# A change to a kernel

A Trainium2 kernel in raw Bass. Each change is traced through the code before it is run; then its result is given, and at the end why.

## The inputs

From the reference program:

~~~python
kernel_name = 'mk_flamingo_gated_d1_seqx_r4_d9e327'
~~~

The reference program's inputs, by name, type and shape:

~~~text
x: float32 [16, 512, 256]
ctx_512: float32 [16, 64, 128]
g_xattn: float32 [1]
g_ffn: float32 [1]
L0_xattn_Wk: float32 [256, 256]
L0_xattn_bk: float32 [256]
L0_xattn_Wq: float32 [256, 256]
L0_xattn_bq: float32 [256]
L0_xattn_Wv: float32 [256, 256]
L0_xattn_bv: float32 [256]
L0_xattn_Wck: float32 [128, 256]
L0_xattn_bck: float32 [256]
L0_xattn_Wcq: float32 [256, 256]
L0_xattn_bcq: float32 [256]
L0_xattn_Wcv: float32 [128, 256]
L0_xattn_bcv: float32 [256]
L0_xattn_Wp: float32 [256, 256]
L0_xattn_bp: float32 [256]
L0_ffn_router_w: float32 [256, 16]
L0_ffn_router_bias: float32 [16]
L0_ffn_expert_gate_w: float32 [15, 256, 128]
L0_ffn_expert_up_w: float32 [15, 256, 128]
L0_ffn_expert_down_w: float32 [15, 128, 256]
L0_ffn_conv_w: float32 [128, 256, 3]
L0_ffn_shared_up_w: float32 [256, 128]
L0_ffn_shared_down_w: float32 [128, 256]
~~~

## The kernel

This version passes the check below. Parts that the changes do not touch are left out, as marked.

~~~python
from contextlib import ExitStack
import concourse.bass as bass
from concourse import mybir
ALU = mybir.AluOpType
ACT = mybir.ActivationFunctionType
F32 = mybir.dt.float32
BF16 = mybir.dt.bfloat16
I32 = mybir.dt.int32
U32 = mybir.dt.uint32
AX = mybir.AxisListType.X
P = 128
HEAD_GROUP = 4
# ... lines 13 to 33 left out
    def upto(self, kind, b, name):
        return self.start(kind, b) + self.names(kind).index(name) + 1
    def slot(self, kind, name, ring):
        before = self.start(kind, 1) - self.credit
# ... lines 38 to 51 left out
def attention_phase(nc, x, ctx, g_xattn, W, x1s, g_ffn, router_w, router_bias, turned, rows, keep, ffn, scratch, out):
    B, T, C = x.shape
    TC, CC = ctx.shape[1:]
    H, D = 16, C // 16
    E, N = router_w.shape[1], B * T
# ... lines 57 to 65 left out
    GROUP = [("X", 0), ("X", 1), ("A", 0), ("B", 0), ("A", 1), ("B", 1), ("C", 0),
# ... lines 67 to 69 left out
    NST = 2 * len(GROUP)
# ... lines 71 to 110 left out
        for table, on in ((PREV_UNITS, prev), (CUR_UNITS, cur), (NEXT_UNITS, nxt)):
# ... lines 112 to 138 left out
    LB = B - 1
    def NEXT_START(b):
        return VU.start("last" if b == B - 1 else "post" if b == B else "mid", b)
    SU, VU = Events(scalar_units, LB), Events(vector_units, LB)
# ... lines 143 to 153 left out
    with ExitStack() as st:
        def sb(name, shape, dt=F32):
            return st.enter_context(nc.sbuf_tensor(name, shape, dt))
        def sem(name):
            return st.enter_context(nc.semaphore(name))
# ... lines 159 to 174 left out
        gate = sb("gate", [P, 1])
# ... lines 176 to 183 left out
        xn = sb("xn", [P, QT, C])
# ... lines 185 to 211 left out
        before, ones = sb("before", [P, P], BF16), sb("ones", [P, P], BF16)
# ... lines 213 to 232 left out
        weights_in = sem("weights_in")
# ... lines 234 to 240 left out
        vector_drained = sem("vector_drained")
# ... lines 242 to 282 left out
        experts = ExpertStage(nc, st, ffn, scratch, keep, N, memory)
        flat_parts = parts[:, :, :].rearrange("p s t -> p (s t)").bitcast(F32)
        memory = dict(inputs=[flat.rearrange("p (k t) -> p k t", k=KC) for flat in (
# ... lines 286 to 293 left out
                      got=[pt[g][:, :, :].rearrange("p a b -> p (a b)") for g in range(2)], ident=ident, gate=gate2,
# ... lines 295 to 297 left out
        combine = CombineStage(nc, st, x1s, ffn, scratch, keep, out, experts, memory)
        block = st.enter_context(nc.Block())
        def over_batches(eng, body, skip=()):
            if "pro" not in skip:
                body("pro", 0)
            body("first", 0)
            for b in range(1, B - 1):
                body("mid", b)
            body("last", B - 1)
            body("post", B)
        @block.sync
        def _(sp):
# ... lines 310 to 323 left out
            def read_stack(kind, b, c, pair, width=2):
# ... lines 325 to 327 left out
                if kind != "pro":
                    sp.wait_ge(scalar_filled, SU.upto(kind, b, ("st", c, LAST_OF_PAIR[pair])))
                heads = slice(2 * pair, 2 * pair + width)
# ... lines 331 to 341 left out
            def max_rows(kind, b, c, g):
                heads = slice(HEAD_GROUP * g, HEAD_GROUP * (g + 1))
                sp.wait_ge(vector_drained, VU.upto(kind, b, ("mT", c, g)))
# ... lines 345 to 349 left out
            wnat = {"q": W["Wq"], "cq": W["Wcq"], "k": W["Wk"]}
            for n, w in wnat.items():
                sp.dma_start(raw[n], w.rearrange("(k p) c -> p k c", p=P)).then_inc(first_in, 16)
            sp.dma_start(raw_ck, W["Wck"]).then_inc(first_in, 16)
            for i, n in enumerate(("bq", "bcq", "bk", "bck")):
                sp.dma_start(bias_rows[2 * i:2 * i + 2, :], W[n].rearrange("(c p) -> c p", p=P)).then_inc(first_in, 16)
            load_ctx(0)
            sp.dma_start(wv[:, :, :], W["Wv"].rearrange("(k p) c -> p k c", p=P)).then_inc(weights_in, 16)
            sp.dma_start(wcv[:, :], W["Wcv"]).then_inc(weights_in, 16)
            sp.dma_start(gate[:, :], g_xattn.partition_broadcast(P)).then_inc(weights_in, 16)
            sp.dma_start(wp[:, :, :], W["Wp"].rearrange("(k p) c -> p k c", p=P)).then_inc(weights_in, 16)
            for c in range(KC):
                for t in range(QT):
                    sp.dma_start(bv[:, c, t, :], W["bv"][c * P:(c + 1) * P].partition_broadcast(P)).then_inc(weights_in, 16)
            sp.dma_start(bcv[:, :], W["bcv"].partition_broadcast(P)).then_inc(weights_in, 16)
            sp.dma_start(bpg[:, :], W["bp"].partition_broadcast(P)).then_inc(weights_in, 16)
            sp.wait_ge(xn_ready, 1)
            load_x(1)
            sp.wait_ge(scalar_filled, SU.upto("pro", 0, ("xT", QT - 1)))
# ... lines 369 to 375 left out
            experts.write_spare(sp)
            def body(kind, b):
                prev, cur, nxt = PARTS[kind]
                if cur:
                    max_rows(kind, b, 0, 1)
                if kind == "last":
                    sp.wait_ge(vector_drained, VU.upto(kind, b, ("v", 1)))
                    sp.wait_ge(xn_ready, B + 1)
                    sp.wait_ge(scr_written, 16 * KC * B)
                    sp.wait_ge(turned_saved, 16 * combine.AHEAD)
                    combine.load_weights(sp)
                    for n in range(combine.AHEAD):
                        combine.load_xT(sp, n)
                if nxt:
                    write_parts(kind, b, 0)
                if kind == "pro":
                    for pair in (0, 2):
                        read_stack(kind, b, 0, pair, width=HEAD_GROUP)
                elif nxt:
                    for pair in (0, 1):
                        read_stack(kind, b, 0, pair)
                if kind == "post":
                    sp.wait_ge(vector_drained, VU.upto(kind, b, ("wp", QT - 1)))
                    sp.dma_start(x1s[b - 1].rearrange("(p t) c -> p t c", t=QT), xr[:, :, :]).then_inc(x1_stored, 16)
                    sp.wait_ge(vector_drained, VU.upto(kind, b, ("rT", QT - 1)))
                    sp.dma_start(turned[b - 1], xT2[:, :, :].rearrange("p k t -> p (k t)")).then_inc(turned_saved, 16)
                if cur:
                    max_rows(kind, b, 1, 0)
                if nxt and cur:
                    for pair in range(2, HU // 2):
# ... lines 406 to 411 stand in the diff
                    read_stack(kind, b, 1, 0, width=HEAD_GROUP)
                    max_rows(kind, b, 0, 0)
                    read_stack(kind, b, 1, 2, width=HEAD_GROUP)
                elif nxt:
                    for pair in range(HU // 2):
                        if pair == 2:
                            max_rows(kind, b, 0, 0)
                        read_stack(kind, b, 1, pair)
            body("pro", 0)
            body("first", 0)
            for b in range(1, B - 1):
# ... lines 423 to 431 stand in the diff
            sp.wait_ge(scattered, 16 * 2 * QT * B)
            experts.sync(sp, combine.early_loads)
            combine.sync(sp)
        @block.gpsimd
        def _(pool):
            def rstd_of(n):
                pool.wait_ge(mv_ready, n)
                pool.sem_inc(passed, 1)
                pool.tensor_scalar(rstd[:, :], mv[:, :, 1], EPS, None, ALU.add).then_inc(rstd_step, 1)
# ... lines 441 to 470 left out
            pool.memset(experts.tail[:, :], 0.0).then_inc(route_pool, 1)
            pool.iota(keep["starts"][:, :], pattern=[[bucket(N), E]], base=0, channel_multiplier=0,
                      allow_small_or_imprecise_dtypes=True).then_inc(route_pool, 1)
            experts.gpsimd_setup(pool)
# ... lines 475 to 477 left out
            pool.iota(experts.tail[:, C:C + experts.NTAILS].bitcast(I32), pattern=[[P, experts.NTAILS]], base=first_unused(N, E - 1),
                      channel_multiplier=1).then_inc(route_pool, 1)
            SCATTERS = {(0, 0): (2, 3), (0, 1): (4, 5), (1, 0): (6, 7), (1, 1): (0, 1)}
            def route_rstd(b):
                pool.wait_ge(mv2_ready, b)
                pool.sem_inc(passed, 1)
                pool.tensor_scalar(rstd2[:, :], mv2[:, :, 1], EPS, None, ALU.add).then_inc(rstd2_step, 1)
# ... lines 485 to 515 left out
            def split_max(kind, b, c, g):
                n = MSPLIT.upto(kind, b, (c, g))
                pool.wait_ge(vector_drained, VU.start(kind, b) - (0 if kind == "first" else 2) if (c, g) == (0, 1) else
                             VU.upto(kind, b, ("sm", c, LAST_SM[g])))
                if c == 1:
                    pool.wait_ge(vector_filled, VU.upto(kind, b, ("mT", 0, 1)))
                elif g == 0 and PARTS[kind][1]:
                    pool.wait_ge(vector_filled, VU.upto(kind, b, ("mT", 1, 1)))
# ... lines 524 to 534 left out
            def mask_group(kind, b, c, g):
                for k, name in enumerate(GROUP):
# ... lines 537 to 545 left out
                    pool.wait_ge(scalar_drained, SU.upto(kind, b, ("st", c, len(GROUP) * g + k)))
# ... lines 547 to 555 left out
            def add_cross(kind, b, c, g):
                pool.wait_ge(vector_drained, VU.upto(kind, b, ("tU", c, g, "s")) if (c, g) != (1, 0) else NEXT_START(b + 1))
                h = HU * c + HEAD_GROUP * g
                dst = y[:, :, h:h + HEAD_GROUP, :]
                pool.tensor_tensor(dst, dst, yc[g][:, :, :, :], ALU.add).then_inc(y_added, 1)
# ... lines 561 to 563 left out
            def body(kind, b):
                prev, cur, nxt = PARTS[kind]
                if cur:
                    split_max(kind, b, 0, 1)
                if kind == "post":
                    for i in SCATTERS[0, 0]:
                        scatter(b - 1, i)
                if prev:
                    add_cross(kind, b - 1, 1, 0)
                    add_cross(kind, b, 1, 1)
                    pool.wait_ge(xr_in, b * 16)
                    for t in range(QT):
                        last = pool.tensor_tensor(xr[:, t, :], xr[:, t, :], bpg[:, :], ALU.add)
                    last.then_inc(xres_ready, 1)
                    if kind == "post":
                        for i in SCATTERS[0, 1] + SCATTERS[1, 0]:
                            scatter(b - 1, i)
                if nxt and cur:
                    low_parts(kind, b, 0)
                if cur:
                    mask_group(kind, b, 0, 0)
                if prev:
                    route_rstd(b)
                if cur:
                    split_max(kind, b, 1, 0)
                    mask_group(kind, b, 0, 1)
                    split_max(kind, b, 1, 1)
                    add_cross(kind, b, 0, 0)
                if nxt and cur:
                    low_parts(kind, b, 1)
                if nxt and not cur:
                    rstd_of(2)
                    split_max(kind, b, 0, 0)
                if cur:
                    mask_group(kind, b, 1, 0)
                    add_cross(kind, b, 0, 1)
                    if nxt:
                        split_max(kind, b, 0, 0)
                    mask_group(kind, b, 1, 1)
                elif prev:
                    for i in SCATTERS[1, 1]:
                        scatter(b, i)
# ... lines 606 to 612 left out
            pool.wait_ge(experts.yo_padded, 1)
            experts.gpsimd(pool)
        @block.scalar
        def _(act):
            def gates():
                act.wait_ge(weights_in, 16 * NW)
                act.activation(gate[:, :], gate[:, :], ACT.Tanh).then_inc(gate_ready, 1)
# ... lines 620 to 623 left out
            def transposed(kind, b):
                for t in range(QT):
                    act.wait_ge(scalar_filled, SU.upto(kind, b, ("xT", t)))
# ... lines 627 to 631 left out
            def projected(kind, b, c):
# ... lines 633 to 635 left out
                for i, cols in enumerate(COLS):
                    act.wait_ge(scalar_filled, SU.upto(kind, b, ("proj", c, i)))
                    act.activation(q32[:, cols], bank(kind, ("proj", c, i))[:, 0:cols.stop - cols.start], ACT.Identity,
                                   bias=bias[:, 2 * i + c:2 * i + c + 1]).then_inc(scalar_drained, 1)
                    act.wait_ge(scalar_drained, SU.upto(kind, b, ("proj", c, i)))
# ... lines 641 to 648 left out
            def unnormalised(kind, b, w, c, g):
                if c == 1:
                    act.wait_ge(vector_filled, VU.upto(kind, b, ("tU", 0, g, w)))
                elif g == 0:
                    act.wait_ge(vector_filled, VU.start(kind, b))
                elif PARTS[kind][0]:
                    act.wait_ge(vector_filled, VU.upto(kind, b, ("tU", 1, 1, w)))
# ... lines 656 to 660 left out
            def next_rows(kind, b):
                act.wait_ge(xn_ready, LN.upto(kind, b, 0))
                act.dma_start(xt[:, :, :], x[min(b + 2, B - 1)].rearrange("(t p) c -> p t c", p=P)).then_inc(x_in, 16)
                if b + 2 < B:
                    act.wait_ge(scalar_filled, SU.upto(kind, b, ("xT", QT - 1)))
                    for i in range(2):
                        act.dma_start(ctile[i * TC:(i + 1) * TC, :], ctx[b + 2]).then_inc(ctx_in, 16)
            def finished_rows(kind, b, c, k):
                if (c, k) == (0, 14):
                    act.wait_ge(vector_drained, VU.upto(kind, b, ("wp", QT - 1)))
                    act.dma_start(x1s[b - 1].rearrange("(p t) c -> p t c", t=QT), xr[:, :, :]).then_inc(x1_stored, 16)
                elif (c, k) == (1, 3):
                    act.wait_ge(vector_drained, VU.upto(kind, b, ("rT", QT - 1)))
# ... lines 674 to 677 left out
            def exponentials(kind, b, c, k):
# ... lines 679 to 681 left out
                act.wait_ge(scalar_filled, SU.upto(kind, b, ("st", c, k)))
                dst = ct[g][:, name[1], :] if name[0] == "X" else pt[g][:, PT_SLOT[name], :]
                act.activation(dst, bank(kind, ("st", c, k))[:, :], ACT.Exp, scale=SCALE).then_inc(scalar_drained, 1)
            def body(kind, b):
# ... lines 686 to 732 left out
        def _(dve):
# ... lines 734 to 747 left out
            def rest_placed():
                dve.wait_ge(weights_in, 16 * NW)
                dve.wait_ge(gate_ready, 1)
                dve.tensor_scalar(wp[:, :, :], wp[:, :, :], gate[:, 0:1], None, ALU.mult).then_inc(setup_vec, 1)
                dve.tensor_scalar(bpg[:, :], bpg[:, :], gate[:, 0:1], None, ALU.mult).then_inc(y_added, 4)
# ... lines 753 to 762 left out
            def filled(kind, b, name):
                dve.wait_ge(vector_filled, VU.upto(kind, b, name))
# ... lines 765 to 787 left out
            def values(kind, b, c):
# ... lines 789 to 791 left out
                dve.tensor_tensor(vst[:, :, c, :, 0:D], ps[:, :].rearrange("p (t h d) -> p t h d", t=QT, d=D),
                                  bv[:, c, :, :].rearrange("p t (h d) -> p t h d", d=D), ALU.add).then_inc(vector_drained, 1)
            def cross_values(kind, b, c):
# ... lines 795 to 801 left out
                last.then_inc(vector_drained, 1)
# ... lines 803 to 809 left out
            def route_step_of(kind, b, what):
                bc = [P, QT, E]
                if what[0] == "stats":
                    t = what[1]
                    dve.wait_ge(vector_drained, VU.upto(kind, b, ("wp", t)))
# ... lines 815 to 832 left out
                elif what[0] == "rT":
# ... lines 834 to 837 left out
                    dve.tensor_copy(xT2[:, :, t * P:(t + 1) * P],
                                    ps[:, 0:KC * P].rearrange("p (k t) -> p k t", k=KC)).then_inc(vector_drained, 1)
                elif what[0] == "rl":
                    ps = filled(kind, b, what)
                    dve.tensor_tensor(logit[:, :, :], ps[:, 0:QT * E].rearrange("p (t e) -> p t e", e=E), rb[:, :, :],
                                      ALU.add).then_inc(vector_drained, 1)
                elif what == "max":
                    dve.wait_ge(vector_drained, VU.upto(kind, b, ("rl",)))
# ... lines 846 to 882 left out
                elif what == "both":
                    linked(b)
                    dve.tensor_tensor(both[:, :, :], hot[:, 0, :, :], hot[:, 1, :, :], ALU.add).then_inc(hot_ready, 1)
# ... lines 886 to 891 left out
                elif what[0] == "rk":
# ... lines 893 to 898 left out
                    dve.tensor_tensor(running[:, :], running[:, :], ps[:, QT * E:(QT + 1) * E],
                                      ALU.add).then_inc(vector_drained, 1)
# ... lines 901 to 903 left out
                elif what == "at":
                    linked(b)
                    dve.wait_ge(vector_drained, VU.upto(kind, b, ("rk",)))
# ... lines 907 to 928 left out
            def next_rows():
# ... lines 930 to 932 left out
                dve.wait_ge(scalar_filled, SU.upto("pro", 0, ("xT", QT - 1)))
                for t in range(QT):
                    ln_apply(2, t)
            def beside(kind, b, c, k):
                if PARTS[kind][1] and PARTS[kind][2]:
# ... lines 938 to 942 left out
                    if (c, k) in LN_ROWS:
                        if LN_ROWS[c, k] == 0:
                            dve.wait_ge(scalar_filled, SU.upto(kind, b, ("xT", QT - 1)))
# ... lines 946 to 965 left out
            def maxima(kind, b, c, ks):
                for k in ks:
# ... lines 968 to 976 left out
                    dve.tensor_reduce(dst, src, axis=AX, op=ALU.max, negate=True).then_inc(vector_drained, 1)
            def max_transposed(kind, b, c, g):
                ps = filled(kind, b, ("mT", c, g))
                dve.tensor_copy(mT[c][g][:, :], ps[:, :].bitcast(BF16)[0:3 * HU, 0:T]).then_inc(vector_drained, 1)
            def normalise(kind, b, c, g, w):
# ... lines 982 to 989 left out
                dve.tensor_tensor(dst, ps[:, :, :, 0:D], recip[w][:, :, :].unsqueeze(3).to_broadcast([P, QT, HEAD_GROUP, D]),
                                  ALU.mult).then_inc(vector_drained, 1)
            def output_transposed(kind, b, k):
                ps = filled(kind, b, ("yT", k))
                dve.tensor_copy(yT[:, k, :], ps[:, :]).then_inc(vector_drained, 1)
            def output_rows(kind, b, t):
# ... lines 996 to 998 left out
                dve.tensor_tensor(xr[:, t, :], ps[:, 0:C], xr[:, t, :], ALU.add).then_inc(vector_drained, 1)
            def body(kind, b):
                prev, cur, nxt = PARTS[kind]
                if cur:
                    values(kind, b, 1)
                    cross_values(kind, b, 1)
                if kind == "pro":
                    for t in range(QT):
                        ln_stats(1, t)
                    ln_aggregate(1)
                if prev:
                    for w in ("x", "s"):
                        normalise(kind, b, 1, 1, w)
                if kind == "pro":
                    for t in range(QT):
                        ln_apply(1, t)
                    weights_placed()
                for c in range(KC):
                    for i in range(4):
                        if i < 3 and (cur if c == 0 else nxt) and kind != "pro":
                            maxima(kind, b, 1 - c, (2 * i, 2 * i + 1))
                        if nxt:
                            subtract_part(kind, b, c, i)
                        if kind == "pro" and i > 0:
                            low_part(kind, b, c, i - 1)
                    if kind == "pro":
                        low_part(kind, b, c, 3)
                        if c == 0:
                            rest_placed()
                            next_rows()
                        else:
                            maxima(kind, b, 0, range(SM_PRE))
                    for k in range(NST):
                        beside(kind, b, c, k)
                    if cur:
                        for w in ("x", "s"):
                            normalise(kind, b, c, 0, w)
            over_batches(dve, body)
# ... lines 1037 to 1046 stand in the diff
            experts.vector(dve)
            combine.vector(dve)
        @block.tensor
        def _(pe):
# ... lines 1051 to 1060 left out
            def claim_s(kind, b, name):
                n = SU.upto(kind, b, name) - RING
                if kind != "pro" or n > 0:
                    pe.wait_ge(scalar_drained, n)
                return banks_s[SU.slot(kind, name, RING)]
            def claim_v(kind, b, name):
                n = VU.upto(kind, b, name) - RING
                if kind != "pro" or n > 0:
                    pe.wait_ge(vector_drained, n)
                return banks_v[(VU.upto(kind, b, name) - 1) % RING]
# ... lines 1071 to 1114 left out
            def score_unit(kind, b, c, k):
                g, (what, j) = k // len(GROUP), GROUP[k % len(GROUP)]
                ps = claim_s(kind, b, ("st", c, k))
# ... lines 1118 to 1157 left out
            def pv_cross_products(kind, b, c, g):
                pe.wait_ge(pv_drained, PV.upto(kind, b, ("x", c, g)) - 2)
                pe.wait_ge(scalar_drained, SU.upto(kind, b, ("st", c, len(GROUP) * g + 1)))
# ... lines 1161 to 1181 left out
            def route_unit(kind, b, name):
# ... lines 1183 to 1188 left out
                elif name[0] == "rl":
                    pe.wait_ge(vector_drained, VU.upto(kind, b, ("rT", QT - 1)))
# ... lines 1191 to 1211 left out
            def output_projection(kind, b, t):
                if t == 0:
                    pe.wait_ge(vector_drained, VU.upto(kind, b, ("yT", KC - 1)))
# ... lines 1215 to 1237 left out
            def shared_units(c, k):
                if (c, k) == (0, 0):
                    pe.wait_ge(scalar_drained, SU.upto("last", LB, ("st", KC - 1, NST - 1)))
                    pe.wait_ge(pv_drained, PV.upto("last", LB, ("s", KC - 1, 1)))
                    combine.conv_turned(pe)
                if (c, k) == (0, 3):
                    pe.wait_ge(combine.conv_ready, KC)
                if (c, k) == (0, 8):
# ... lines 1246 to 1256 stand in the diff
                    pe.wait_ge(m_in[c][0], 16 * (b + 1))
                    pe.wait_ge(vector_drained, VU.start(kind, b))
                for k in range(NST):
                    if cur:
                        if k == len(GROUP):
# ... lines 1262 to 1272 left out
                    if kind == "post":
# ... lines 1274 to 1283 left out
            def body(kind, b):
                prev, cur, nxt = PARTS[kind]
                if cur:
                    value_products(kind, b, 1)
                    cross_value_products(kind, b, 1)
                if nxt:
                    transpose_inputs(kind, b)
                if prev:
                    for w in ("x", "s"):
                        transpose_sums(kind, b, 1, 1, w)
                if kind == "pro":
                    weights_placed()
                if nxt:
                    pe.wait_ge(scalar_drained, SU.upto(kind, b, ("xT", QT - 1)))
                for c in range(KC):
                    for i in range(4):
                        if nxt:
                            projections(kind, b, c, (i,))
                        if (c, i) == (1, 0) and cur and nxt:
                            transpose_sums(kind, b, 0, 0, "s")
                        if i < 3 and (cur if c == 0 else nxt) and kind != "pro":
                            for k in (2 * i, 2 * i + 1):
                                max_unit(kind, b, 1 - c, k)
                    if kind == "pro" and c == 1:
                        rest_placed()
                        for k in range(SM_PRE):
                            max_unit(kind, b, 0, k)
                    main(kind, b, c)
# ... lines 1312 to 1317 stand in the diff
            experts.tensor(pe, combine.h_ready)
            combine.tensor(pe)
LANES = 8
ROW = 264
def expert_tiles(N, ER):
    return (2 * N + ER * (P - 1)) // P
def bucket(N):
    return N + P
def first_result(N, ER):
    return ER * bucket(N) + LANES * P
def first_unused(N, ER):
    return first_result(N, ER) + 2 * N
class ExpertStage:
# ... lines 1331 to 1333 left out
    def __init__(self, nc, st, W, sc, keep, N, memory):
        ER, C, I = W["expert_gate_w"].shape
        KC, RING = C // P, self.RING
        NT = expert_tiles(N, ER)
        NB = (NT + P - 1) // P
        self.W, self.memory, self.keep = W, memory, keep
        self.N, self.ER, self.E, self.C, self.I, self.KC, self.NT, self.NB = N, ER, ER + 1, C, I, KC, NT, NB
        self.NSTEPS = NT + self.DOWN_LAG
        self.rows = sc["rows"]
        self.SPARE = ER * bucket(N)
        E = ER + 1
        def sb(name, shape, dt=F32):
            return st.enter_context(nc.sbuf_tensor(name, shape, dt))
        def sem(name):
            return st.enter_context(nc.semaphore(name))
# ... lines 1349 to 1356 left out
        weights = self.flat[:, 0:ER * self.ALLW].rearrange("p (e w) -> p e w", e=ER)
        self.wgu = weights[:, :, 0:KC * 2 * I].rearrange("p e (k m i) -> p e k m i", k=KC, m=2)
        self.wd = weights[:, :, KC * 2 * I:]
# ... lines 1360 to 1369 left out
        self.ge, self.jumps = sb("ge", [P, NB, ER]), sb("jumps", [P, NB, ER])
# ... lines 1371 to 1375 left out
        self.NTAILS = ER + LANES
# ... lines 1377 to 1379 left out
        self.weights_in, self.pool_setup = sem("c_weights"), sem("c_pool")
# ... lines 1381 to 1384 left out
        self.x_in = [sem(f"xg_in{r}") for r in range(self.XLANES)]
        self.xT_filled, self.xT_drained = sem("cxT_filled"), sem("cxT_drained")
        self.gu_filled, self.silu_ready, self.h_ready = sem("cgu_filled"), sem("silu_ready"), sem("ch_ready")
# ... lines 1388 to 1399 stand in the diff
                         self.tail[:, self.ER + n:self.ER + n + ROW]).then_inc(self.tails_in, 16)
    def write_tails(self, sp, experts):
        sp.wait_ge(self.tails_ready, 1)
        for e in experts:
            row = sp.value_load(self.tails_i[0:1, e:e + 1], min_val=0, max_val=self.SPARE - P)
            sp.dma_start(self.rows[bass.ds(row, P), :], self.tail[:, e:e + ROW]).then_inc(self.tails_in, 16)
# ... lines 1406 to 1434 left out
    def scalar(self, act):
        RING, NT, GU_LAG = self.RING, self.NT, self.GU_LAG
# ... lines 1437 to 1452 left out
    def vector_table(self, dve):
        n = [0]
        def link(ins):
            n[0] += 1
            ins.then_inc(self.table_step, 1)
            dve.wait_ge(self.table_step, n[0])
        E, ER, NB, NT = self.E, self.ER, self.NB, self.NT
        running, starts = self.memory["running"][:, :], self.keep["starts"][:, :]
        tiles, tiles_i, ends, num, jump = self.tiles, self.tiles_i, self.ends, self.num, self.jump
        ge, jumps, expert, offset, place = self.ge, self.jumps, self.expert, self.offset, self.place
        dve.wait_ge(self.pool_setup, 2)
        dve.tensor_copy(num[:, :], self.num_i[:, :])
        link(dve.tensor_scalar(tiles_i[:, 0:NB], self.num_i[:, :], LANES - 1, None, ALU.bitwise_and))
        dve.tensor_scalar(self.spare[:, :], tiles_i[:, 0:NB], float(P), float(self.SPARE), ALU.mult, ALU.add)
        link(dve.tensor_tensor(tiles[:, :], running, starts, ALU.subtract))
        link(dve.tensor_scalar(tiles[:, :], tiles[:, :], float(P - 1), None, ALU.add))
        link(dve.tensor_copy(tiles_i[:, :], tiles[:, :]))
        link(dve.tensor_scalar(tiles_i[:, :], tiles_i[:, :], 7, None, ALU.logical_shift_right))
        link(dve.tensor_copy(tiles[:, :], tiles_i[:, :]))
        link(dve.tensor_copy(ends[0][:, :], tiles[:, :]))
        src = 0
        for d in (1, 2, 4, 8):
            dve.tensor_copy(ends[1 - src][:, 0:d], ends[src][:, 0:d])
            link(dve.tensor_tensor(ends[1 - src][:, d:E], ends[src][:, d:E], ends[src][:, 0:E - d], ALU.add))
            src = 1 - src
        assert src == 0
        link(dve.scalar_tensor_tensor(out=jump[:, :], in0=tiles[:, :], scalar=-float(P), in1=jump[:, :], op0=ALU.mult, op1=ALU.add))
        dve.tensor_scalar(jump[:, ER - 1:ER], jump[:, ER - 1:ER], float(LANES * P), None, ALU.add)
        bc = [P, NB, ER]
        link(dve.tensor_tensor(ge[:, :, :], num[:, :].unsqueeze(2).to_broadcast(bc),
                               ends[0][:, 0:ER].unsqueeze(1).to_broadcast(bc), ALU.is_ge))
        dve.tensor_reduce(expert[:, :], ge[:, :, :], axis=AX, op=ALU.add)
        link(dve.tensor_tensor(jumps[:, :, :], ge[:, :, :], jump[:, 0:ER].unsqueeze(1).to_broadcast(bc), ALU.mult))
        dve.tensor_scalar(expert[:, :], expert[:, :], float(ER - 1), None, ALU.min)
        link(dve.tensor_reduce(offset[:, :], jumps[:, :, :], axis=AX, op=ALU.add))
        dve.tensor_scalar(place[:, 1, :], expert[:, :], float(self.ALLW), None, ALU.mult)
        link(dve.scalar_tensor_tensor(out=offset[:, :], in0=num[:, :], scalar=float(P), in1=offset[:, :],
                                      op0=ALU.mult, op1=ALU.add))
        dve.tensor_tensor(place[:, 0, :], offset[:, :], self.spare[:, :], ALU.min).then_inc(self.place_ready, 1)
    def vector_turned(self, dve):
        NB, NT, turned = self.NB, self.NT, self.memory["bank_table"]
        dve.wait_ge(self.place_turned, 1)
        dve.tensor_copy(self.rows_i[:, :], turned[0:1, 0:NT]).then_inc(self.rows_ready, 1)
        dve.tensor_copy(self.table[:, :], turned[0:1, NB * P:NB * P + NT]).then_inc(self.table_ready, 1)
    def stage(self, dve, i):
        at = dve.value_load(self.table[0:1, i:i + 1], min_val=0, max_val=(self.ER - 1) * self.ALLW)
        if i >= self.RING:
            dve.wait_ge(self.gu_filled, i - self.RING + 1)
        dve.tensor_copy(self.staged[i % self.RING].rearrange("p k m i -> p (k m i)"),
                        self.flat[:, bass.ds(at, self.KC * 2 * self.I)]).then_inc(self.weights_staged, 1)
    def vector_first(self, dve):
# ... lines 1504 to 1510 stand in the diff
        RING, NT, GU_LAG, DOWN_LAG = self.RING, self.NT, self.GU_LAG, self.DOWN_LAG
        psGU, psY = self.memory["banks_gu"], self.memory["banks_y"]
        for j in range(self.NSTEPS):
# ... lines 1514 to 1516 left out
            if 0 <= i < NT:
# ... lines 1518 to 1520 left out
                dve.tensor_tensor(self.hT[i % RING], self.sg[i % RING], psGU[i % RING][:, P:2 * P], ALU.mult).then_inc(self.h_ready, 1)
# ... lines 1522 to 1532 left out
                last = pe.transpose(turned[0:1, (q * NB + t) * P:(q * NB + t + 1) * P], self.place[:, q, t:t + 1], ident[:, :])
        last.then_inc(self.place_turned, 1)
    def tensor(self, pe, hidden_ready):
# ... lines 1536 to 1542 stand in the diff
        at = down_rows(0)
        for j in range(self.NSTEPS):
            if j < NT:
                if j >= 2:
# ... lines 1547 to 1574 left out
class CombineStage:
    AHEAD = 4
    def __init__(self, nc, st, x1s, W, sc, keep, out, experts, memory):
        B, T, C = out.shape
        QT, KC = T // P, C // P
        I = W["shared_up_w"].shape[1]
        TAPS = W["conv_w"].shape[2]
        PAD = TAPS - 1
        self.x1s, self.W, self.keep, self.out, self.experts = x1s, W, keep, out, experts
        self.rows_turned = sc["turned"]
        R0 = first_result(B * T, experts.ER)
        self.results = sc["rows"][R0:R0 + 2 * B * T, :].rearrange("(b p m) w -> b p m w", p=P, m=2 * QT)
        self.B, self.T, self.C, self.QT, self.KC, self.I, self.TAPS, self.PAD = B, T, C, QT, KC, I, TAPS, PAD
        def sb(name, shape, dt=F32):
            return st.enter_context(nc.sbuf_tensor(name, shape, dt))
        def sem(name):
            return st.enter_context(nc.semaphore(name))
        self.psT, self.psD = memory["banks_t"], memory["banks_d"]
        self.hole_banks, self.loop_banks = memory["hole_banks"], memory["loop_banks"]
        self.at, self.xT = memory["sums"], memory["inputs"]
        self.th, self.h = memory["tanh"], [memory["hidden"][:, i, :] for i in range(self.AHEAD)]
# ... lines 1596 to 1598 left out
        self.down = memory["dense"][:, KC * I:KC * I + C]
        self.got = [memory["got"][i // 2][:, i % 2 * 2 * QT * C:(i % 2 + 1) * 2 * QT * C]
                    .rearrange("p (m t c) -> p m t c", m=2, t=QT) for i in range(4)]
        self.ident, self.gate = memory["ident"], memory["gate"]
        self.w = [sb(f"wt{i}", [P, 2, QT]) for i in range(4)]
        self.loaded, self.conv_ready = sem("d_loaded"), sem("d_conv_ready")
        self.pe_setup = sem("d_pe_setup")
        self.x1_in = [sem(f"d_x1_in{i}") for i in range(4)]
        self.xT_in = [sem(f"d_xT_in{i}") for i in range(4)]
        self.got_in = [sem(f"got_in{i}") for i in range(4)]
# ... lines 1609 to 1618 stand in the diff
        sp.dma_start(self.conv_raw, self.W["conv_w"]).then_inc(self.loaded, 16)
        sp.dma_start(self.up, self.W["shared_up_w"].rearrange("(k p) i -> p k i", p=P)).then_inc(self.loaded, 16)
        sp.dma_start(self.down, self.W["shared_down_w"]).then_inc(self.loaded, 16)
    def load_xT(self, sp, b):
        sp.dma_start(self.xT[b % 4].rearrange("p k t -> p (k t)"), self.rows_turned[b]).then_inc(self.xT_in[b % 4], 16)
    def load_x1(self, sp, b):
        sp.dma_start(self.at[b % 4], self.x1s[b].rearrange("(p t) c -> p t c", t=self.QT)).then_inc(self.x1_in[b % 4], 16)
    def load_got(self, sp, b):
        sp.dma_start(self.got[b % 4].rearrange("p m t c -> p (m t) c"), self.results[b][:, :, 0:self.C]).then_inc(self.got_in[b % 4], 16)
    def early_loads(self, sp, i):
        n, rest = divmod(i - 16, 4)
# ... lines 1630 to 1635 stand in the diff
        B, NT = self.B, self.experts.NT
        for r in range(LANES):
            sp.wait_ge(self.experts.y_saved[r], 16 * ((NT - r + LANES - 1) // LANES))
        for b in range(4):
            self.load_got(sp, b)
        for b in range(B):
            if b + 8 < B:
                sp.wait_ge(self.u_filled, b + 5)
                self.load_xT(sp, b + 8)
            if b + 4 < B:
# ... lines 1646 to 1656 stand in the diff
                self.load_x1(sp, b + 3)
        for r in range(4):
            sp.wait_ge(self.saved[r], 16 * (B // 4 + (r == (B - 1) % 4)))
    def scalar_setup(self, act):
# ... lines 1661 to 1664 left out
    def tanh(self, act, n):
        if n >= 1:
            act.wait_ge(self.silu_ready, n)
        act.wait_ge(self.g_filled, n + 1)
# ... lines 1669 to 1676 stand in the diff
            self.tanh(act, n)
    def gated(self, dve, n, banks, slot):
        psG, psU = banks
        h = self.h[slot]
        dve.wait_ge(self.tanh_ready, n + 1)
        dve.scalar_tensor_tensor(out=h, in0=self.th, scalar=1.0, in1=psG[:, :],
                                 op0=ALU.add, op1=ALU.mult).then_inc(self.silu_ready, 1)
        dve.wait_ge(self.silu_ready, n + 1)
        dve.wait_ge(self.u_filled, n + 1)
# ... lines 1686 to 1692 stand in the diff
        dve.tensor_copy(self.w[r][:, :, :], self.keep["weight"][:, bass.ds(b * 2, 2), :]).then_inc(self.weights_ready, 1)
    def vector(self, dve):
        QT = self.QT
        def term(b, r, m):
            for t in range(QT):
                last = dve.scalar_tensor_tensor(out=self.at[r][:, t, :], in0=self.got[r][:, m, t, :],
# ... lines 1699 to 1730 stand in the diff
                self.weights_of(dve, b + 3, (b + 3) % 4)
    def conv_turned(self, pe):
        pe.wait_ge(self.loaded, 16 * self.NL)
# ... lines 1734 to 1738 left out
    def gate_products(self, pe, n, r, psG):
        KC, TAPS, T, PAD, xT = self.KC, self.TAPS, self.T, self.PAD, self.xT[r]
        pe.wait_ge(self.xT_in[r], self.landed(n, r))
# ... lines 1742 to 1746 left out
        last.then_inc(self.g_filled, 1)
# ... lines 1748 to 1751 left out
        last.then_inc(self.u_filled, 1)
    def hole_gate(self, pe, n):
        if n >= 2:
# ... lines 1755 to 1766 stand in the diff
                                     self.down, start=True, stop=True)
                last.then_inc(self.down_filled, 1)
        def body(b, r):
            n = b + self.AHEAD
            pe.wait_ge(self.h_ready, n - 1)
            self.gate_products(pe, n, r, self.loop_banks[r % 2][0])
            self.up_products(pe, n, r, self.loop_banks[r % 2][1])
            down(b, r)
        pe.wait_ge(self.experts.xT_drained, NT)
        pe.wait_ge(self.experts.h_ready, NT)
        pe.wait_ge(self.experts.y_drained, NT)
        with pe.Fori(0, (self.B - self.AHEAD) // 4) as i:
            for r in range(4):
                body(4 * i + r, r)
        for b in range(self.B - self.AHEAD, self.B):
            down(b, b % 4)
def flamingo_gated_block(nc, x, ctx_512, g_xattn, g_ffn, Wk, bk, Wq, bq, Wv, bv, Wck, bck, Wcq, bcq, Wcv, bcv, Wp, bp,
                         router_w, router_bias, expert_gate_w, expert_up_w, expert_down_w, conv_w, shared_up_w,
                         shared_down_w, out):
    B, T, C = x.shape
    N, QT, E = B * T, T // P, router_w.shape[1]
    attention = dict(Wk=Wk, bk=bk, Wq=Wq, bq=bq, Wv=Wv, bv=bv, Wck=Wck, bck=bck, Wcq=Wcq, bcq=bcq, Wcv=Wcv, bcv=bcv,
                     Wp=Wp, bp=bp)
    ffn = dict(router_w=router_w, router_bias=router_bias, expert_gate_w=expert_gate_w, expert_up_w=expert_up_w,
               expert_down_w=expert_down_w, conv_w=conv_w, shared_up_w=shared_up_w, shared_down_w=shared_down_w)
    def dram(name, shape, dt=F32):
        return nc.dram_tensor(name, shape, dt, kind="Internal").ap()
# ... lines 1794 to 1797 left out
    with ExitStack() as st:
        keep = dict(weight=st.enter_context(nc.sbuf_tensor("keep_weight", [P, B * 2, QT], F32)),
                    starts=st.enter_context(nc.sbuf_tensor("keep_starts", [P, E], F32)))
# ... lines 1801 to 1824 left out
~~~

## The check

Each version is built for the chip and then run in the instruction-level simulator with its race detector on. The run must end, and the outputs must be finite and agree with the reference within bounds. A version can fail by a data race, a semaphore race, a deadlock, NaN or inf, wrong values, a read of memory that it has not written, or a refusal by the build. The simulator fills memory that was never written with NaN and refuses most reads of bytes that still belong to an earlier tile.

## Change 1, to the kernel above

~~~diff
--- before.py
+++ after.py
@@ -406,6 +406,11 @@
                         read_stack(kind, b, 0, pair)
                 if cur:
                     max_rows(kind, b, 1, 1)
+                if kind == "last":
+                    sp.wait_ge(scalar_filled, SU.upto(kind, b, ("st", 0, NST - 1)))
+                    experts.load_weights(sp, 0)
+                    sp.wait_ge(scalar_filled, SU.upto(kind, b, ("st", 1, len(GROUP) - 1)))
+                    experts.load_weights(sp, 1)
                 if nxt:
                     write_parts(kind, b, 1)
                 if kind == "pro":
@@ -423,9 +428,9 @@
                 body("mid", b)
             body("last", B - 1)
             sp.wait_ge(scalar_filled, SU.upto("last", LB, ("st", KC - 1, NST - 1)))
-            experts.load_weights(sp)
+            experts.load_weights(sp, 2)
             body("post", B)
-            experts.write_tails(sp, range(0, 8))
+            experts.write_tails(sp, range(0, 9))
             experts.sync_table(sp)
             sp.wait_ge(x1_stored, B * 16)
             sp.wait_ge(turned_saved, B * 16)
@@ -1037,10 +1042,10 @@
             dve.wait_ge(vector_drained, VU.upto("post", B, ("rk",)))
             experts.vector_tails(dve)
             combine.scale_down(dve)
+            experts.vector_table(dve)
             combine.vector_hole(dve, 0)
-            experts.vector_table(dve)
+            experts.vector_turned(dve)
             combine.vector_hole(dve, 1)
-            experts.vector_turned(dve)
             combine.vector_hole(dve, 2)
             experts.vector_first(dve)
             combine.vector_hole(dve, 3)
@@ -1246,11 +1251,10 @@
                     combine.hole_gate(pe, 0)
                 if (c, k) == (0, 23):
                     combine.hole_up(pe, 0)
+                    pe.wait_ge(vector_drained, VU.upto("post", B, ("rl",)))
+                    combine.hole_up(pe, 1)
                 if (c, k) == (1, 13):
-                    pe.wait_ge(vector_drained, VU.upto("post", B, ("rl",)))
                     combine.hole_gate(pe, 1)
-                    combine.hole_up(pe, 1)
-                    combine.hole_gate(pe, 2)
             def main(kind, b, c):
                 prev, cur, nxt = PARTS[kind]
                 if cur:
@@ -1312,6 +1316,7 @@
             over_batches(pe, body)
             pe.wait_ge(vector_drained, VU.upto("post", B, ("rk",)))
             experts.tensor_table(pe)
+            combine.hole_gate(pe, 2)
             combine.hole_up(pe, 2)
             combine.hole_gate(pe, 3)
             combine.hole_up(pe, 3)
@@ -1388,12 +1393,13 @@
         self.weights_staged = sem("weights_staged")
         self.y_filled, self.y_drained = sem("cy_filled"), sem("cy_drained")
         self.y_saved = [sem(f"cy_saved{r}") for r in range(LANES)]
-    def load_weights(self, sp):
+    def load_weights(self, sp, part):
+        e = slice(*((0, 8), (8, 12), (12, self.ER))[part])
         for k in range(self.KC):
             for m, n in enumerate(("expert_gate_w", "expert_up_w")):
-                sp.dma_start(self.wgu[:, :, k, m, :],
-                             self.W[n][:, k * P:(k + 1) * P, :].rearrange("e p i -> p e i")).then_inc(self.weights_in, 16)
-        sp.dma_start(self.wd, self.W["expert_down_w"].rearrange("e i c -> i e c")).then_inc(self.weights_in, 16)
+                sp.dma_start(self.wgu[:, e, k, m, :],
+                             self.W[n][e, k * P:(k + 1) * P, :].rearrange("e p i -> p e i")).then_inc(self.weights_in, 16)
+        sp.dma_start(self.wd[:, e, :], self.W["expert_down_w"][e, :, :].rearrange("e i c -> i e c")).then_inc(self.weights_in, 16)
     def write_spare(self, sp):
         for n in range(LANES):
             sp.dma_start(self.rows[self.SPARE + n * P:self.SPARE + (n + 1) * P, :],
@@ -1504,7 +1510,7 @@
         for yo in self.yo:
             last = dve.memset(yo[:, self.C:ROW], 0.0)
         last.then_inc(self.yo_padded, 1)
-        dve.wait_ge(self.weights_in, 16 * 5)
+        dve.wait_ge(self.weights_in, 16 * 15)
         dve.wait_ge(self.table_ready, 1)
         self.stage(dve, 0)
     def vector(self, dve):
@@ -1536,7 +1542,7 @@
         RING, NT, KC, C = self.RING, self.NT, self.KC, self.C
         psX, psGU, psY = self.memory["banks_x"], self.memory["banks_gu"], self.memory["banks_y"]
         ident, flat = self.memory["ident"], self.flat
-        pe.wait_ge(self.weights_in, 16 * 5)
+        pe.wait_ge(self.weights_in, 16 * 15)
         pe.wait_ge(self.table_ready, 1)
         def down_rows(i):
             return pe.value_load(self.table[0:1, i:i + 1], min_val=0, max_val=(self.ER - 1) * self.ALLW)
@@ -1609,10 +1615,10 @@
         self.saved = [sem(f"d_saved{i}") for i in range(4)]
         self.g_filled, self.u_filled, self.tanh_ready = sem("d_g"), sem("d_u"), sem("tanh_ready")
         self.silu_ready, self.h_ready = sem("silu_gate"), sem("d_h_ready")
-        self.down_filled, self.term_added, self.done = sem("down_filled"), sem("term_added"), sem("d_done")
+        self.down_filled, self.term_added, self.down_added = sem("down_filled"), sem("term_added"), sem("down_added")
         self.weights_ready = sem("d_weights_ready")
         self.NL = 3
-        self.DONE0 = 2
+        self.ADDED0 = 2
     def landed(self, b, r):
         return 4 * (b - r) + 16
     def load_weights(self, sp):
@@ -1630,6 +1636,7 @@
         if rest == 0 and 0 <= n < 4:
             self.load_x1(sp, n)
         elif rest == 0 and 4 <= n < 8:
+            sp.wait_ge(self.g_filled, n - 3)
             sp.wait_ge(self.u_filled, n - 3)
             self.load_xT(sp, n)
     def sync(self, sp):
@@ -1646,11 +1653,12 @@
                 sp.wait_ge(self.term_added, 2 * b + 2)
                 self.load_got(sp, b + 4)
             out = self.out[b].rearrange("(t p) c -> p t c", p=P)
+            sp.wait_ge(self.term_added, 2 * b + 2)
             if b < B - 1:
-                sp.wait_ge(self.done, self.DONE0 + 2 * b + 2)
+                sp.wait_ge(self.down_added, self.ADDED0 + 2 * b + 2)
                 sp.dma_start(out, self.at[b % 4]).then_inc(self.saved[b % 4], 16)
             for i in range(2 if b == B - 1 else 0):
-                sp.wait_ge(self.done, self.DONE0 + 2 * b + i + 1)
+                sp.wait_ge(self.down_added, self.ADDED0 + 2 * b + i + 1)
                 sp.dma_start(out[:, 2 * i:2 * i + 2, :], self.at[b % 4][:, 2 * i:2 * i + 2, :]).then_inc(self.saved[b % 4], 16)
             if b >= 1 and b + 3 < B:
                 sp.wait_ge(self.saved[(b - 1) % 4], 16 * ((b - 1) // 4 + 1))
@@ -1669,8 +1677,10 @@
         psG = (self.hole_banks if n < self.AHEAD else self.loop_banks)[n % 2][0]
         act.activation(self.th, psG[:, :], ACT.Tanh, scale=0.5).then_inc(self.tanh_ready, 1)
     def scalar_hole(self, act):
-        self.experts.write_tails(act, range(8, self.experts.ER))
-        for n in range(1, self.AHEAD):
+        self.experts.write_tails(act, range(9, 12))
+        self.tanh(act, 1)
+        self.experts.write_tails(act, range(12, self.experts.ER))
+        for n in range(2, self.AHEAD):
             self.tanh(act, n)
     def scalar(self, act):
         for n in range(self.AHEAD, self.B):
@@ -1686,7 +1696,7 @@
         dve.tensor_tensor(h, h, psU[:, :], ALU.mult).then_inc(self.h_ready, 1)
     def scale_down(self, dve):
         dve.wait_ge(self.loaded, 16 * self.NL)
-        dve.tensor_scalar(self.down, self.down, self.gate[:, 0:1], 0.5, ALU.mult, ALU.mult).then_inc(self.done, self.DONE0)
+        dve.tensor_scalar(self.down, self.down, self.gate[:, 0:1], 0.5, ALU.mult, ALU.mult).then_inc(self.down_added, self.ADDED0)
     def vector_hole(self, dve, n):
         self.gated(dve, n, self.hole_banks[n % 2], n)
     def weights_of(self, dve, b, r):
@@ -1699,32 +1709,42 @@
                                                 scalar=self.w[r][:, m, t:t + 1], in1=self.at[r][:, t, :],
                                                 op0=ALU.mult, op1=ALU.add)
             last.then_inc(self.term_added, 1)
-        def terms(b, r):
+        def terms(b, r, added=False):
             dve.wait_ge(self.weights_ready, b + 1)
             dve.wait_ge(self.x1_in[r], self.landed(b, r))
             dve.wait_ge(self.got_in[r], self.landed(b, r))
+            if added:
+                dve.wait_ge(self.down_added, self.ADDED0 + 2 * b + 2)
             term(b, r, 0)
             dve.wait_ge(self.term_added, 2 * b + 1)
             term(b, r, 1)
             dve.wait_ge(self.term_added, 2 * b + 2)
-        def body(b, r, ahead):
+        def last_product(b, r, ahead):
+            dve.wait_ge(self.x1_in[r], self.landed(b, r))
             for i in range(2):
                 dve.wait_ge(self.down_filled, 2 * b + i + 1)
                 d = self.at[r][:, 2 * i:2 * i + 2, :].rearrange("p t c -> p (t c)")
-                dve.tensor_tensor(d, self.psD[i][:, :], d, ALU.add).then_inc(self.done, 1)
+                dve.tensor_tensor(d, self.psD[i][:, :], d, ALU.add).then_inc(self.down_added, 1)
             if ahead:
                 self.gated(dve, b + self.AHEAD, self.loop_banks[r % 2], r)
+        for b in range(4):
+            self.weights_of(dve, b, b)
         for b in range(3):
-            self.weights_of(dve, b, b)
-        for b in range(2):
-            terms(b, b)
-        with dve.Fori(0, (self.B - self.AHEAD) // 4) as i:
+            last_product(b, b, True)
+            terms(b, b, added=True)
+            self.weights_of(dve, b + 4, b)
+        terms(3, 3)
+        last_product(3, 3, True)
+        for b in (4, 5):
+            terms(b, b % 4)
+        with dve.Fori(0, (self.B - 2 * self.AHEAD) // 4) as i:
             for r in range(4):
-                body(4 * i + r, r, True)
-                terms(4 * i + r + 2, (r + 2) % 4)
-                self.weights_of(dve, 4 * i + r + 3, (r + 3) % 4)
+                b = 4 * i + r + 4
+                last_product(b, r, True)
+                terms(b + 2, (r + 2) % 4)
+                self.weights_of(dve, b + 3, (r + 3) % 4)
         for b in range(self.B - self.AHEAD, self.B):
-            body(b, b % 4, False)
+            last_product(b, b % 4, False)
             if b + 2 < self.B:
                 terms(b + 2, (b + 2) % 4)
             if b + 3 < self.B:
@@ -1755,12 +1775,13 @@
             pe.wait_ge(self.h_ready, n - 1)
         self.gate_products(pe, n, n, self.hole_banks[n % 2][0])
     def hole_up(self, pe, n):
+        pe.wait_ge(self.xT_in[n], 16)
         self.up_products(pe, n, n, self.hole_banks[n % 2][1])
     def tensor(self, pe):
         C, NT = self.C, self.experts.NT
         def down(b, r):
             pe.wait_ge(self.h_ready, b + 1)
-            pe.wait_ge(self.done, self.DONE0 + 2 * b)
+            pe.wait_ge(self.down_added, self.ADDED0 + 2 * b)
             for i in range(2):
                 for t in range(2):
                     last = pe.matmul(self.psD[i][:, t * C:(t + 1) * C], self.h[r][:, (2 * i + t) * P:(2 * i + t + 1) * P],
~~~

### Trace

**1. The diff in order.**
- sp `body("last")`: waits on `st(0,NST-1)` and `st(1,len(GROUP)-1)`, with weight parts 0 and 1. Part 2 takes the old place.
- sp tails become 0..8. Act takes 9..11, then `tanh(1)`, then 12 onward.
- dve: `vector_table` before hole 0, `vector_turned` before hole 1.
- pe: `hole_up(1)` and the `rl` wait move to (0,23). `hole_gate(2)` moves behind `tensor_table`.
- `load_weights` slices experts, and the totals become 16*15.
- `done` becomes `down_added`, and `early_loads` gains a `g_filled` wait.
- The sp store waits on `term_added`.
- The dve combine loop puts the down product before the terms for batches 0..2.
- `hole_up` waits on `xT_in[n]`.

**2. Do early weights overwrite live score operands?** `flat` overlays something that the old code released only at `st(KC-1,NST-1)`. The allocation is left out. From printed sizes, `psGU[..][:, P:2*P]` gives I=128. With C=256 and KC=2, `ALLW` = 512+256 = 768 fp32 = 3072 B. A stacked head of three bf16 rows of T=512 is also 3*1024 = 3072 B, if that is the layout. Eight experts then equal c=0's eight heads, and experts 8..11 equal group 0 of c=1. The cuts (0,8), (8,12), (12,ER) and the two waits match that layout exactly. `scalar_filled` comes from PE, whose matmuls complete in program order, so the reads are over at each wait.

**3. Other users of those bytes in "last".** Max units of c=1 belong to the c=0 pass and come before c=1 scores. In "last", `nxt` is false, so no `write_parts`, `read_stack` or `low_parts` refills a stack. The max-row DMAs for c=0 are waited through `m_in` by PE before the scores that use them. Those of (1,0) come before the c=1 group 0 scores. The `max_rows(…,1,1)` DMA may still be in flight, but it serves group 1, which part 2 covers after the old wait.

**4. Can sp's new waits stall the kernel?** After `max_rows(1,1)`, sp has no further work in "last" that PE needs: the remaining branches are under `nxt` or "post". PE can reach `st(1,11)` without it.

**5. Weight count.** Each part issues KC*2+1 = 5 DMAs, so there are 15 in all. Both printed waiters demand 240, the full sum, so no partial mixture satisfies them. Slices of W and of `wgu` have equal shapes [P, n, I], and `wd` gives [P, n, C].

**6. Does the `rl` wait at (0,23) hang?** PE waits for dve to drain `rl`, so PE must have issued the `rl` unit by then. The route placement for "post" is left out. The old `hole_gate(2)` at (1,13) waited `h_ready` 1, which dve gives only after `rk`, so `rl` and `rk` were issued by (1,13). Act waits for `rT` at (1,3) in other kinds, which does not fix `rl` in "post". This remains open, and the printed lines show no cycle.

**7. Banks of `hole_up(1)`.** It writes `hole_banks[1][1]` after the same `rl` wait as before. The only later unit with evidence is `rk`. The old wait did not cover its drain either, although the unit was already issued by (1,13), so its bank cannot be this one. `hole_gate(1)` follows the wait in PE order.

**8. Up before gate.** `u_filled` reaches 2 while `g_filled` is 1. `early_loads` for n=5 used to trust `u_filled>=2`. It now adds `g_filled>=2`, so xT slot 1 is not overwritten under `hole_gate(1)`. `hole_up(1)` no longer follows its gate's load wait, and `pe.wait_ge(self.xT_in[n], 16)` supplies one. In the main loop gate precedes up, so sp's `u_filled>=b+5` suffices.

**9. The hole chain.** dve: table gives `place_ready`, then hole 0 (`tanh_ready` 1, `u_filled` 1) gives `h_ready` 1, then turned. PE: `tensor_table` needs only `place_ready`, then gate 2 needs `h_ready` 1. Act: three tails, then `tanh(1)` needs `silu_ready` 1 and `g_filled` 2. Then dve hole 1 gives `h_ready` 2, PE gate 3 follows, and act does tanh 2 and 3. Tails wait on `tails_ready`, which dve gives before any of this. No cycle appears.

**10. Does `bank_table` overlap hole banks?** The old order left gate 2's result in `hole_banks[0][0]` across the table transposes, and wrote up 2, gate 3 and up 3 with no wait on `vector_turned`. None of those banks can be shared in passing code, except as `[1][1]` or `[1][0]` holding hole 1 before its read. Old up 1 and gate 1 were filled at (1,13), and dve read hole 1 only after `vector_table`, while PE was free to transpose. That rules these out too.

**11. Combine, first trips.** `weights_of` 0..3 bring `weights_ready` to 4.
- b=0: down adds bring `down_added` from 2 to 4. `gated(4)` writes h[0] after `down_filled` 2, so PE's reads of h[0] are finished. `terms(0, added)` waits for 4, then `term_added` reaches 2, and `weights_of(4,0)` follows the wait for 2.
- b=1: the wait is for 6, and terms reach 4. b=2: 8 and 6.
- `terms(3)` reaches 8 and is waited before `last_product(3)`, which brings `down_added` to 10.
- `terms(4)` and `terms(5)` use w[0], w[1].

**12. sp against that.** sp b=0 loads got 4 after `term_added>=2` and stores after both semaphores (2 and 4). The new unconditional `term_added` wait stands before every store; for batches 0..2, whose down adds now come first, the wait before `load_got` already asks for the same count. `terms(4)` expects `x1_in[0]` 4*4+16 = 32, which matches. Its `u_filled` waits for b=0..3 are 5, 6, 7, 8. PE body(2) needs `h_ready` 5 from `gated(4)`, and body(3) needs 6 from `gated(5)`. sp b=2 gives x1 5 for `terms(5)`.

**13. Middle and end.** Loop b=4: PE `down(4)` needs `down_added` 10, which is present. `terms(6)` takes x1 6 from sp b=3 (`down_added` 10, `term_added` 8). `weights_of(7,3)` follows `terms(3)`. b=5: `terms(7)` uses x1 7 from sp b=4 (`down_added` 12, `term_added` 10). The loop covers 4..B-5, and gated products reach B-1. The tail does `terms(B-2)`, `terms(B-1)` and weight B-1 once each. PE runs B-4 bodies, matching 4 + (B-8) gated calls.

**14. Same-engine hazards.** The Trainium skill's VectorE page says DRAIN does not make a same-engine read-after-write safe. Each in-place update of `at` is separated by a `down_added` or `term_added` wait. The two halves of a down add are disjoint, and w is waited through `weights_ready`. The changed sum order only moves rounding.

**15. Tails.** Ranges 0..8, 9..11 and 12..ER-1 cover each expert once, so `tails_in` keeps its total.

**16. Weighing.** No fault is established. The riskiest new access is the early weight DMA over the score stacks, closed by the two `scalar_filled` waits if the layout is as the sizes indicate. Next is the `rl` wait at (0,23), whose placement is unseen and would be a deadlock if wrong. The forecast is a pass.

Verdict before the run: it passes the check (chance of passing: 78 in 100).

### Result

The version passed the check. It also gave the right result on a Trainium2 chip.

## Why change 1 passed

A near version failed with a data race:

~~~text
RaceCondition: Single-core race (core 0)
READ(xn) without proper synchronization with prior op WRITE(xn) that updates d_xT_in1 to 16, but this READ only waited on d_xT_in1 >= 0. The prior op is SDMA packets on HWDGE queue of SP (qSPDynamicHW) engines 0,1,2,3,4,5,6,7,8,9,10,11,12,13,14,15 (#1071 on engine 0).
Prior Instruction I-1678 :  SP DMACopy out=[dt.float32@xn_set:[[1024, 128], [1, 1024]]] in=[dt.float32@turned_rows_set+131072:[[1024, 128], [1, 1024]]] queue=qSPDynamicHW mode=Copy oob_is_err=True cce_op=AluOpType.bypass single_packet=False ant_dge_precooked=True  update:S[d_xT_in1]+=16
[cut]
~~~

From that version to this one:

~~~diff
--- before.py
+++ after.py
@@ -1776,4 +1776,5 @@
         self.gate_products(pe, n, n, self.hole_banks[n % 2][0])
     def hole_up(self, pe, n):
+        pe.wait_ge(self.xT_in[n], 16)
         self.up_products(pe, n, n, self.hole_banks[n % 2][1])
     def tensor(self, pe):
~~~

Moving `combine.hole_up(pe, 1)` from (1,13) to (0,23) puts it before `combine.hole_gate(pe, 1)`. Both products read xT slot 1. The printed load wait stands in `gate_products` as `pe.wait_ge(self.xT_in[r], self.landed(n, r))`, and `landed(1, 1)` is 16. In the old order the gate went first on PE, so its wait covered the up product too. For products 0, 2 and 3 the gate still goes first.

The version shown adds `pe.wait_ge(self.xT_in[n], 16)` to `hole_up`, so product 1 reads only after the full increment of 16.

The near version differs only in lacking that line. Its message names a write of `xn` from `turned_rows_set+131072`, raising `d_xT_in1` by 16. With 1024 elements on 128 partitions per batch, that offset is batch 1. The read had "only waited on d_xT_in1 >= 0". The printed part of the message does not name the reader. The one line that removes the race stands in `hole_up`, and it waits on `d_xT_in1` only for n=1, so the read belongs to `hole_up(1)`. The `rl` wait concerns vector work and does not order this load.

The message reports the missing wait, and the Trainium skill's DMA page states the rule: only the full completion count means that the data has landed.

The trace in hindsight. The forecast was right. Step 8 decided it: it saw that `hole_up(1)` no longer follows its gate's load wait and closed this with the new line, which is the near version's missing line. Step 16 ranked the early weight DMA as riskier; the near run bears on the other access. Steps 2 and 3 rest on the left-out stack layout, step 6 on the unseen place of the `rl` unit, and steps 7 and 10 infer unseen bank assignments from the old order. The pass settles, for the simulator, that no deadlock arises at (0,23) and that the early weight loads and hole banks raise no race. The chip run gave the right result.

To carry over. When a consumer is moved ahead of a sibling that reads the same DMA-filled buffer, check whether the sibling held the only load wait. If it did, the moved consumer needs the load's completion ahead of it, for example by its own wait for the full completion count.
